# A change to a kernel

A Trainium2 kernel in raw Bass. Each change is traced through the code before it is run; then its result is given, and at the end why.

## The inputs

From the reference program:

~~~python
kernel_name = 'mk_hybrid_d1_jaxref_r4_18c4ee'
~~~

The reference program's inputs, by name, type and shape:

~~~text
L0_attn_a_x: float32 [16, 512, 256]
L0_attn_a_Wq: float32 [256, 256]
L0_attn_a_Wk: float32 [256, 256]
L0_attn_a_Wv: float32 [256, 256]
L0_attn_a_Wo: float32 [256, 256]
L0_attn_b_Wq: float32 [256, 256]
L0_attn_b_bq: float32 [256]
L0_attn_b_Wk: float32 [256, 256]
L0_attn_b_bk: float32 [256]
L0_attn_b_Wv: float32 [256, 256]
L0_attn_b_bv: float32 [256]
L0_attn_b_Wf: float32 [16, 256]
L0_attn_b_bf: float32 [16]
L0_attn_b_Wo: float32 [256, 256]
L0_attn_b_bo: float32 [256]
L0_ffn_router_w: float32 [64, 256]
L0_ffn_w_gate: float32 [64, 256, 192]
L0_ffn_w_up: float32 [64, 256, 192]
L0_ffn_w_down: float32 [64, 192, 256]
L0_ffn_ws_gate_up: float32 [256, 384]
L0_ffn_ws_down: float32 [192, 256]
~~~

## The kernel

This version passes the check below. Parts that the changes do not touch are left out, as marked.

~~~python
import math
import numpy as np
def wait(eng, sem, value):
    if not isinstance(value, int) or value > 0:
        eng.wait_ge(sem, value)
def passed_by(eng, passed):
    eng.sem_inc(passed, 1)
def walk(eng, total, trip, look_back, stages):
    deepest = max(lag for lag, _ in stages)
    lead = trip * -(-(deepest + look_back) // trip)
    def step(s, k, peeled):
        for lag, stage in stages:
            if not peeled or 0 <= s - lag < total:
                stage(s - lag, (k - lag) % trip)
    for s in range(lead):
        step(s, s % trip, True)
    with eng.Fori(lead // trip, total // trip) as i:
        for k in range(trip):
            step(i * trip + k, k, False)
    for s in range(total, total + deepest):
        step(s, s % trip, True)
def turns(n, k, trip):
    return n // trip if isinstance(n, int) else (n - k) // trip
Q_PARTS = (0, 0, 1, 1, 0, 2)
K_PARTS = (0, 1, 0, 1, 2, 0)
MAX_SLOTS = 3
LAYERS = 2
EDGE = 64
def operands(parts, q, k, b, f, slots):
    for tile, parts_of, half in ((q, Q_PARTS, 0), (k, K_PARTS, 2)):
        for slot in slots:
            src = parts[b, 4 * parts_of[slot] + half + f].rearrange("(g e d) t -> e d g t", e=2, d=16)
# ... lines 33 to 38 stand in the diff
    import concourse.bass as bass
# ... lines 40 to 46 stand in the diff
    SEQS = 16
    TILES = SEQS * TPB
    HALF = DK // 2
    with ExitStack() as ctx:
        def sb(name, shape, dt=fp32):
            return ctx.enter_context(nc.sbuf_tensor("a1_" + name, shape, dt))
        def pb(name, shape, dt=fp32):
            return ctx.enter_context(nc.psum_tensor("a1_" + name, shape, dt))
        def sem(name):
            return nc.alloc_semaphore("a1_" + name)
        w_rows = sb("w_rows", [P, 6, D])
        w_qk = sb("w_qk", [P, 2, 2 * D])
        w_v = sb("w_v", [P, 2, D])
        ident = const["ident_sb"]
# ... lines 61 to 69 left out
        shift = sb("shift", [P, TPB, 1])
        xn = sb("xn", [P, TPB, D])
        xnT = sb("xnT", [P, 2, 2, P])
        rot_cos = sb("rot_cos", [P, 2, 2 * D])
        rot_sin = sb("rot_sin", [P, 2, 2 * D])
        qk = sb("qk", [P, 2, 2 * D])
        v = sb("v", [P, 2, TPB, D])
        rest = sb("rest", [P, 2, 2 * D])
# ... lines 78 to 85 stand in the diff
        stats_done, mv_done, ve_done, rstd_done, xn_done = (sem(n) for n in ("stats_done", "mv_done", "ve_done", "rstd_done", "xn_done"))
        x_turned, xnT_done, qk_projected, v_projected, v_copied = (sem(n) for n in ("x_turned", "xnT_done", "qk_projected", "v_projected", "v_copied"))
# ... lines 88 to 94 stand in the diff
        def _(sp):
            sp.dma_start(ident[:], const["ident"]).then_inc(ident_in, 16)
            for i, w in enumerate((wq, wk, wv)):
                sp.dma_start(w_rows[:, 2 * i:2 * i + 2, :], w.rearrange("(c p) d -> p c d", p=P)).then_inc(w_in[i], 16)
            def load(n, k):
                j, u = k % TPB, k % 2
                wait(sp, xn_done, n - TRIP + 1)
# ... lines 102 to 105 left out
            def store_v(n, k):
                if k % TPB == TPB - 1:
                    sp.wait_ge(v_copied, n + 1)
                    first = (n - TPB + 1) * P
                    sp.dma_start(dram["v"][bass.ds(first, S), :].rearrange("(t p) d -> p t d", p=P), v[:, k // TPB]).then_inc(v_stored[k // TPB], 16)
            def store_parts(n, k):
                if k % TPB == TPB - 1:
                    sp.wait_ge(high_done, n + 1)
                    sp.wait_ge(mid_done, n + 1)
                    sp.wait_ge(low_done, n + 1)
                    sp.dma_start(dram["parts"][turns(n, k % TPB, TPB)].rearrange("g p t -> p g t"),
# ... lines 117 to 127 stand in the diff
        def _(pool):
# ... lines 129 to 134 stand in the diff
                nc.gpsimd.tensor_tensor(var_eps[:, u], mean_var[:, j, 1:2], eps[:], ALU.add).then_inc(ve_done, 1)
                pool.wait_ge(ve_done, n + 1)
                nc.gpsimd.tensor_tensor(rstd[:, j], var_eps[:, u], minus_half[:], ALU.pow).then_inc(rstd_done, 1)
            def split(n, k):
                j, u = k % TPB, k % 2
                pool.wait_ge(mid_done, n + 1)
                nc.gpsimd.tensor_tensor(parts[:, k // TPB, 2, :, j * P:(j + 1) * P], rest[:, u, :].rearrange("p (g t) -> p g t", g=4), parts[:, k // TPB, 1, :, j * P:(j + 1) * P],
                                        ALU.subtract).then_inc(low_done, 1)
            def rotated(n, k):
                j, u = k % TPB, k % 2
# ... lines 145 to 153 stand in the diff
                nc.vector.bn_stats(stats[:, u, :], xt[:, k, :]).then_inc(stats_done, 1)
                dve.wait_ge(stats_done, n + 1)
                wait(dve, xn_done, n - 3)
                passed_by(dve, dve_passed)
                nc.vector.bn_aggr(mean_var[:, j, :], stats[:, u, :]).then_inc(mv_done, 1)
            def centre(n, k):
# ... lines 160 to 162 left out
                nc.vector.tensor_scalar(shift[:, j], mean_var[:, j, 0:1], rstd[:, j], -1.0, ALU.mult, ALU.mult).then_inc(shift_done, 1)
            def rotate(n, k):
# ... lines 165 to 178 left out
            def remainder(n, k):
                j, u = k % TPB, k % 2
                dve.wait_ge(high_done, n + 1)
# ... lines 182 to 188 stand in the diff
                act.wait_ge(w_turned, i + 1)
                dst = w_qk[:, :, i * P:(i + 1) * P] if i < 4 else w_v[:, :, (i - 4) * P:(i - 3) * P]
                nc.scalar.activation(dst, ps_t[i % 2][:, 0:2, :], ACT.Copy).then_inc(w_copied, 1)
            def normalise(n, k):
# ... lines 193 to 195 left out
                nc.scalar.activation(xn[:, j, :], xt[:, k, :], ACT.Identity, bias=shift[:, j], scale=rstd[:, j]).then_inc(xn_done, 1)
            def evacuate_x(n, k):
# ... lines 198 to 200 left out
                nc.scalar.activation(xnT[:, u], ps_x[:], ACT.Copy).then_inc(xnT_done, 1)
                if isinstance(n, int) and n < len(ahead) / 2:
                    for held, source in ahead[2 * n:2 * n + 2]:
                        act.dma_start(held, source).then_inc(ahead_loaded, 16)
            def evacuate_v(n, k):
                j, u = k % TPB, k % 2
                act.wait_ge(v_projected, n + 1)
                if j == 0:
                    wait(act, v_stored[k // TPB], 16 * turns(n, k, TRIP))
                nc.scalar.activation(v[:, k // TPB, j, :], ps_v[u][:], ACT.Copy).then_inc(v_copied, 1)
            def high(n, k):
                j, u = k % TPB, k % 2
                act.wait_ge(qk_turned, n + 1)
                if j == 0:
                    wait(act, parts_stored[k // TPB], 16 * turns(n, k, TRIP))
                nc.scalar.activation(parts[:, k // TPB, 0, :, j * P:(j + 1) * P], ps_t[u][:], ACT.Copy).then_inc(high_done, 1)
            def middle(n, k):
                j, u = k % TPB, k % 2
                act.wait_ge(rest_done, n + 1)
                nc.scalar.activation(parts[:, k // TPB, 1, :, j * P:(j + 1) * P], rest[:, u, :].rearrange("p (g t) -> p g t", g=4), ACT.Copy).then_inc(mid_done, 1)
            walk(act, TILES, TRIP, TRIP, [(1, normalise), (7, middle), (2, evacuate_x), (3, evacuate_v), (5, high)])
            act.wait_ge(ahead_loaded, 16 * len(ahead))
        @block.tensor
        def _(pe):
# ... lines 225 to 233 left out
            def turn_x(n, k):
# ... lines 235 to 240 left out
            def project(n, k):
                j, u = k % TPB, k % 2
                pe.wait_ge(xnT_done, n + 1)
                wait(pe, rot_done, n - 1)
                for c in range(2):
                    last = nc.tensor.matmul(ps_qk[u][:], xnT[:, u, c, :], w_qk[:, c, :], start=c == 0, stop=c == 1)
                last.then_inc(qk_projected, 1)
                wait(pe, v_copied, n - 1)
                for c in range(2):
                    last = nc.tensor.matmul(ps_v[u][:], xnT[:, u, c, :], w_v[:, c, :], start=c == 0, stop=c == 1)
                last.then_inc(v_projected, 1)
            def turn_qk(n, k):
                j, u = k % TPB, k % 2
                pe.wait_ge(qk_done, n + 1)
                wait(pe, rest_done, n - 1)
# ... lines 256 to 262 stand in the diff
    from contextlib import ExitStack
    fp32, bf16 = mybir.dt.float32, mybir.dt.bfloat16
    ALU, ACT, AX = mybir.AluOpType, mybir.ActivationFunctionType, mybir.AxisListType
    P, D, H, DK, S = 128, 256, 16, 16, 512
    SEQS, QT = 16, S // P
    PAIRS = H // 2
    PERIOD = 2 * PAIRS
    TOTAL = SEQS * PAIRS
    HALF = H // 2
    VW = 2 * DK
    PART_ROWS = MAX_SLOTS * DK
# ... lines 274 to 284 stand in the diff
    M_RING, S_RING = 3, 4
# ... lines 286 to 292 stand in the diff
            return ctx.enter_context(nc.sbuf_tensor("a2_" + name, shape, dt))
        def pb(name, shape, dt=fp32):
            return ctx.enter_context(nc.psum_tensor("a2_" + name, shape, dt))
# ... lines 296 to 312 stand in the diff
        att = sb("att", [P, 2, QT, D])
        attT = sb("attT", [P, 2, 4, P])
        xo = sb("xo", [P, 2, 2, D])
# ... lines 316 to 331 stand in the diff
        class Pair:
            def __init__(self, base, k):
                self.base, self.k = base, k
# ... lines 335 to 339 left out
        def turn_of(table, per_period, name, step):
            if isinstance(step.base, int):
                return table.get((name, PERIOD * step.base + step.k), -1)
            first = table[name, PERIOD + step.k]
# ... lines 344 to 347 left out
        def s_turn(name, step):
            return turn_of(S_AT, S_PERIOD, name, step)
        def m_bank(name, step):
            s = step.k if not isinstance(step.base, int) else PERIOD * step.base + step.k
            return ps_m[M_AT[name, s if isinstance(step.base, int) else PERIOD + s] % M_RING]
# ... lines 353 to 358 stand in the diff
                for lag, stage in stages:
                    if peeled and not 0 <= PERIOD * base + k - lag < TOTAL:
                        continue
                    stage(Pair(base, k - lag), Pair(base, k))
# ... lines 363 to 371 left out
        def _(sp):
            def load_qk(b, u, f, slots, loaded):
                for to, source in operands(dram["parts"], qs[u], ks[u], b, f, slots):
                    sp.dma_start(to, source).then_inc(loaded[u][f], 16)
            def scores_read(seq, f):
                wait(sp, s_filled, s_turn("score7", seq.ahead(4 * f + 3 + L_S)) + 1)
            def load_m(seq, u, f):
                wait(sp, m_drained, m_turn("shift", seq.ahead(4 * f + 3 + L_TURN)) + 1)
                for r in range(2):
                    row, at = PART_ROWS + r, r * 4
# ... lines 382 to 414 stand in the diff
                for u in range(2):
                    sequence(Pair(i, u * PAIRS), 2 * i + u, u, False)
            for b in (SEQS - 2, SEQS - 1):
# ... lines 418 to 420 left out
            sp.dma_start(const["ahead_x"][:].rearrange("p (t d) -> p t d", d=D), x_rows(x_out, 0)).then_inc(const["ahead_loaded"], 16)
        @block.gpsimd
# ... lines 423 to 434 stand in the diff
            for u in range(2):
# ... lines 436 to 442 stand in the diff
                passed_by(pool, pool_passed)
                nc.gpsimd.tensor_copy(high[:], row_max[:, group % 2]).then_inc(high_set, 1)
                pool.wait_ge(high_set, quarter(n))
                passed_by(pool, pool_passed)
                nc.gpsimd.tensor_copy(high_low[:, :, :, 0, :], high[:]).then_inc(high_wide, 1)
# ... lines 448 to 454 stand in the diff
                passed_by(pool, pool_passed)
                for r in range(2):
                    row, at = EDGE + PART_ROWS + r, HALF + r * 4
                    pool.dma_start(qs[n.u][row:row + 1, f * 4:(f + 1) * 4, 1, :], m_parts[at:at + 4, f, :]).then_inc(m_odd_loaded[f], 16)
            def spread(n, step):
                if n.p != 0:
                    return
                pool.wait_ge(v_loaded, eighth(n, 16))
                wait(pool, pv_done, n.count(2, -2 * PAIRS))
                passed_by(pool, pool_passed)
# ... lines 465 to 470 stand in the diff
                return n.base * (PERIOD // PAIRS * per) + (n.k // PAIRS + 1) * per
            def store(q):
                def stage(n, step):
# ... lines 474 to 476 left out
                    row = n.base * (2 * S) + (n.k // PAIRS) * S + q * 2 * P
                    pool.dma_start(x_out[bass.ds(row, 2 * P), :].rearrange("(t p) d -> p t d", p=P), xo[:, q]).then_inc(stored[q], 16)
                return stage
            walk_pairs(pool, [(L_TURN, split), (L_TURN, load_odd), (L_S, spread), (L_OUT[0] + 1, store(0)), (L_OUT[1] + 1, store(1))])
        @block.tensor
# ... lines 482 to 492 stand in the diff
                    wait(pe, m_drained, m_turn(names[1], step) + 1 - M_RING)
                    for e in range(2):
                        rows = slice(EDGE * e, EDGE * e + PART_ROWS)
                        nc.tensor.matmul(m_bank(names[e], step)[:], qs[u][rows, n.p, 0, t * P:(t + 1) * P], ks[u][rows, n.p, 0, :],
# ... lines 497 to 503 stand in the diff
                bank = m_bank("shift", step)
                for t in range(QT):
                    last = nc.tensor.transpose(bank[0:2 * HALF, t * P:(t + 1) * P], high_low[:, t].rearrange("p e r g -> p (e r g)"), ident[:])
                last.then_inc(m_filled, 1)
            def scores(t):
                def stage(n, step):
                    u = n.u
# ... lines 511 to 518 stand in the diff
                    wait(pe, s_drained, s_turn(names[1], step) + 1 - S_RING)
                    for layer, shift_rows in ((0, 0), (1, 2)):
                        for e in range(2):
                            rows = slice(EDGE * e, EDGE * e + PART_ROWS + shift_rows)
# ... lines 523 to 527 left out
            def mix_values(second):
                def stage(n, step):
                    t = 2 * (n.k % 2) + second
                    group = n.k // 2
                    if t == 0:
# ... lines 533 to 538 stand in the diff
                        last = nc.tensor.matmul(ps_o[VW * j:VW * (j + 1), :], va[n.u][:, t, (h0 + j) * VW:(h0 + j + 1) * VW],
                                                probs[:, group % 2, j, t, :], start=t == 0, stop=t == QT - 1)
                    last.then_inc(pv_done, 1)
                return stage
            def turn_output(n, step):
# ... lines 544 to 546 left out
                pe.wait_ge(o_copied, n.base * (PERIOD // 2) + group + 1)
# ... lines 548 to 552 left out
            def turn_att(q):
                def stage(n, step):
# ... lines 555 to 559 left out
                    for t in range(2):
                        for c in range(2):
                            at = (2 * t + c) * P
# ... lines 563 to 565 left out
            def project(q):
# ... lines 567 to 577 left out
            walk_pairs(pe, [(0, max_products(0)), (L_S, scores(0)), (L_S, scores(1)), (0, max_products(1)),
                            (L_OTURN, turn_output), (L_MIX + 1, mix_values(1)), (L_TURN, turn_shift),
                            (0, max_products(2)), (L_S, scores(2)), (L_S, scores(3)), (0, max_products(3)),
                            (L_ATT[0], turn_att(0)), (L_ATT[1], turn_att(1)), (L_OUT[0], project(0)), (L_OUT[1], project(1)), (L_MIX, mix_values(0))])
        @block.vector
# ... lines 583 to 595 stand in the diff
                wait(dve, m_even_loaded[f], n.base * 64 + n.k // PAIRS * 32)
                wait(dve, m_odd_loaded[f], n.base * 64 + n.k // PAIRS * 32)
                nc.vector.tensor_copy(m_parts[:, f, :], m_bank("shift", step)[0:2 * HALF, :]).then_inc(m_drained, 1)
# ... lines 599 to 610 left out
            def residual(q):
                def stage(n, step):
# ... lines 613 to 615 left out
                    if q == 0:
                        dve.wait_ge(xr_loaded[n.u], n.base * 16 + n.k // PERIOD * 16 + 16)
                    wait(dve, stored[q], n.base * 32 + n.k // PAIRS * 16)
# ... lines 619 to 621 left out
            walk_pairs(dve, [(0, maxima(0)), (0, maxima(1)), (L_OTURN, normalise), (L_TURN, copy_shift), (0, maxima(2)), (0, maxima(3)),
                             (L_OUT[0], residual(0)), (L_OUT[1], residual(1))], unrolled=2)
# ... lines 624 to 637 stand in the diff
                    if j == 0:
                        wait(act, pv_done, n.count(2, t + 1 - 2 * QT))
                    name = f"score{i}"
                    act.wait_ge(s_filled, s_turn(name, step) + 1)
                    nc.scalar.activation(probs[:, group % 2, j, t, :], s_bank(name, step)[:], ACT.Exp, scale=DK ** -0.5).then_inc(s_drained, 1)
# ... lines 643 to 659 left out
def moe_front(nc, tag, dram, x_in, x_out, const):
# ... lines 661 to 663 left out
    ALU, ACT, AX = mybir.AluOpType, mybir.ActivationFunctionType, mybir.AxisListType
    P, D, T, E, SF, CAP = 128, 256, 8192, 64, 192, 128
    SR = SF - P
    TILES, TPR = T // P, 4
    ROUNDS, S = TILES // TPR, TPR * P
    XB, RB = 3, 4
    OWN, EARLY_BUFFERS, KEPT_BUFFERS = 4, 4, 4
# ... lines 671 to 676 left out
    EARLY = ROUNDS // 2
    COUNTED = ROUNDS + L_GATE
    ASSIGN = [COUNTED + k // 2 for k in range(GROUPS)]
# ... lines 680 to 682 left out
    with ExitStack() as ctx:
        def sb(name, shape, dt=fp32):
            return ctx.enter_context(nc.sbuf_tensor(f"{tag}f_" + name, shape, dt))
        def pb(name, shape, dt=fp32):
            return ctx.enter_context(nc.psum_tensor(f"{tag}f_" + name, shape, dt))
        def sem(name):
            return nc.alloc_semaphore(f"{tag}f_" + name)
        w_gu, w_d = const["ws_gate_up_sb"], const["ws_down_sb"]
        ident, rw_rows, spare_row = const["ident_sb"], const["rw_rows"], const["spare_row_sb"]
# ... lines 692 to 700 left out
        early, at = const["early"], 0
# ... lines 702 to 716 left out
        row = in_early("k t d", [RB, TPR, D + E])
# ... lines 718 to 723 left out
        total = sb("total", [P, 2, TPR, 1])
# ... lines 725 to 742 left out
        setup, w_turned, w_copied, pad_stored = (sem(n) for n in ("setup", "w_turned", "w_copied", "pad_stored"))
# ... lines 744 to 1076 left out
def moe_experts(nc, tag, dram, x_out, const):
# ... lines 1078 to 1081 left out
    ALU, ACT, AX = mybir.AluOpType, mybir.ActivationFunctionType, mybir.AxisListType
    P, D, T, E, F = 128, 256, 8192, 64, 192
    PAIRS, C = E // 2, 2
    CD = 2 * F // P
    HALF = P // 2
    DK, H, VF, TERMS, FAR, NO_EXP = 16, 16, 256 + 16, 3, -1e30, -1e4
# ... lines 1088 to 1091 left out
        def sb(name, shape, dt=fp32):
            return ctx.enter_context(nc.sbuf_tensor(f"{tag}e_" + name, shape, dt))
        def pb(name, shape, dt=fp32):
            return ctx.enter_context(nc.psum_tensor(f"{tag}e_" + name, shape, dt))
        def sem(name):
            return nc.alloc_semaphore(f"{tag}e_" + name)
        ident, spare_row = const["ident_sb"], const["spare_row_sb"]
# ... lines 1099 to 1126 left out
        (masks_done, w_turned, w_copied) = (sem(n) for n in ("masks_done", "w_turned", "w_copied"))
# ... lines 1128 to 1345 left out
def forget_attention(nc, x_in, x_out, const):
# ... lines 1347 to 1350 left out
    ALU, ACT, AX = mybir.AluOpType, mybir.ActivationFunctionType, mybir.AxisListType
    P, D, H, DK, B = 128, 256, 16, 16, 8
    STEPS, COLS, GROUPS = 16, 8, 64
    SG = 4
    VB = 12
    VW = 2 * DK
    VF = D + H
    ROWS, HALVES, PAIR = 4, 2, 2
# ... lines 1359 to 1363 left out
    with ExitStack() as ctx:
        def sb(name, shape, dt=fp32):
            return ctx.enter_context(nc.sbuf_tensor("b_" + name, shape, dt))
        def pb(name, shape, dt=fp32):
            return ctx.enter_context(nc.psum_tensor("b_" + name, shape, dt))
        def sem(name):
            return nc.alloc_semaphore("b_" + name)
# ... lines 1371 to 1373 left out
        ident = const["ident_sb"]
# ... lines 1375 to 1387 left out
        xnT = sb("xnT", [P, 2, 2, SG * P])
# ... lines 1389 to 1407 left out
        ps_s = [pb(f"ps_s{u}", [P, HALVES, PAIR * P]) for u in range(ROWS)]
        ps_o = pb("ps_o", [P, 4, P])
# ... lines 1410 to 1678 left out
def held_constants(nc, ctx, a):
    from concourse import mybir
    fp32 = mybir.dt.float32
    P, D, E, SF, STEPS = 128, 256, 64, 192, 16
    held, ahead = {}, []
    def hold(name, shape):
        held[name] = ctx.enter_context(nc.sbuf_tensor("held_" + name, shape, fp32))
        return held[name]
    def rows(w):
# ... lines 1688 to 1692 left out
    source = a["L0_ffn_ws_gate_up"].rearrange("(c p) (h f) -> p c h f", p=P, h=2)
# ... lines 1694 to 1709 left out
    for name, parts in (("b_vf", "vf"), ("b_o", "o")):
        tile, at = hold(name, [P, sum(a["L0_attn_b_b" + m].shape[0] for m in parts)]), 0
# ... lines 1712 to 1718 left out
    for name, n in (("b_first_rows", P), ("b_terms", D + STEPS + D)):
        held[name] = ctx.enter_context(nc.sbuf_tensor("held_" + name, [P, n], mybir.dt.bfloat16))
# ... lines 1721 to 1723 left out
def program(nc, a):
# ... lines 1725 to 1727 left out
    P, D, T, E, SEQS, S = 128, 256, 8192, 64, 16, 512
    SPARE, F = P, 192
    OWN, EARLY, KEPT = 4, 4, 4
    GU, WD, DOWN = 2 * 2 * 2 * F, 2 * 2 * D, 2 * F // P * D
    def scratch(name, shape, dt=fp32):
        return nc.dram_tensor(name, shape, dt).ap()
    split = {"parts": scratch("parts", (SEQS, 12, P, S), bf16), "v": scratch("v", (T, D))}
# ... lines 1735 to 1738 left out
    def mixture(tag, x_in, x_out, x_stored):
        with (nc.sbuf_tensor(tag + "_slots", [P, E], u32) as slots, nc.sbuf_tensor(tag + "_slots_f", [P, E], fp32) as slots_f,
              nc.sbuf_tensor(tag + "_own", [P, OWN * (GU + WD) - WD], fp32) as own, nc.sbuf_tensor(tag + "_early", [P, EARLY * (GU + WD)], fp32) as early,
              nc.sbuf_tensor(tag + "_kept", [P, KEPT * (GU + WD)], fp32) as kept):
            buffers = []
            for memory, n in ((own, OWN), (early, EARLY), (kept, KEPT)):
                for k in range(n):
                    at = k * (GU + WD) - (WD if memory is own and k > 0 else 0)
# ... lines 1747 to 1752 left out
            with nc.cleanup_on_exit():
                moe_experts(nc, tag, routed, x_out, const)
# ... lines 1755 to 1767 stand in the diff
                attention_mix(nc, split, x0, x1, attention)
        mixture("m1", x1, x2, [(landed, 16 * SEQS) for landed in landing["x1_stored"]])
# ... lines 1770 to 1775 left out
def constants():
    P, S, DK, T = 128, 512, 16, 8192
# ... lines 1778 to 1780 left out
    item = np.arange(T // P)
# ... lines 1782 to 1812 left out
~~~

## The check

Each version is built for the chip and then run in the instruction-level simulator with its race detector on. The run must end, and the outputs must be finite and agree with the reference within bounds. A version can fail by a data race, a semaphore race, a deadlock, NaN or inf, wrong values, a read of memory that it has not written, or a refusal by the build. The simulator fills memory that was never written with NaN and refuses most reads of bytes that still belong to an earlier tile. The race detector takes semaphore waits and drains, with what follows from them, as order. Queue order serves between TensorE's matmuls and transposes, except in the row-tile case below; on another engine it does not order a compute instruction's write after an earlier compute instruction's read, whatever the distance. It also counts as data races, when nothing orders them, two engines on one PSUM bank and 32-partition quadrant, reads included; two matmuls from different row tiles of one tiling mode into one bank and quadrant; and two Pool instructions in which different Q7 cores both read or both write the same 16 partitions, the cores being counted from each operand's start partition. A wait on an engine's compute instruction covers its earlier compute instructions. Most reads of SBUF or PSUM bytes last written under another tensor's name are refused, padding included.

## Change 1, to the kernel above

~~~diff
--- before.py
+++ after.py
@@ -33,6 +33,15 @@
             for e in range(2):
                 row = EDGE * e + slot % MAX_SLOTS * 16
                 yield tile[row:row + 16, f * 4:(f + 1) * 4, slot // MAX_SLOTS, :], src[e]
+EARLY_PAIRS = 5
+EARLY_AT, TAIL_AT = 24, 66
+SHIFT_AT = EARLY_AT + 16
+def early_item(s):
+    if EARLY_AT <= s < EARLY_AT + 16:
+        return s - EARLY_AT
+    if TAIL_AT <= s < TAIL_AT + 4 * (EARLY_PAIRS - 4):
+        return 16 + s - TAIL_AT
+    return None
 def first_operands(parts, q, k, b, f):
     return operands(parts, q, k, b, f, range(MAX_SLOTS))
 def attention_project(nc, dram, x_in, wq, wk, wv, const, ahead):
@@ -40,7 +49,7 @@
     from concourse import mybir
     from contextlib import ExitStack
     fp32, bf16 = mybir.dt.float32, mybir.dt.bfloat16
-    ALU, ACT = mybir.AluOpType, mybir.ActivationFunctionType
+    ALU, ACT, AX = mybir.AluOpType, mybir.ActivationFunctionType, mybir.AxisListType
     P, D, H, DK = 128, 256, 16, 16
     TPB, TRIP = 4, 8
     S = TPB * P
@@ -78,8 +87,13 @@
         parts = const["second"][:, 0:2 * 3 * 4 * S].rearrange("p (u k g t) -> p u k g t", u=2, k=3, g=4)
         ps_x = pb("ps_x", [P, 2, P])
         ps_qk = [pb(f"ps_qk{u}", [P, 2 * D]) for u in range(2)]
-        ps_v = [pb(f"ps_v{u}", [P, D]) for u in range(2)]
+        ps_v_bank = pb("ps_v", [P, 2, D])
+        ps_v = [ps_v_bank[:, u, :] for u in range(2)]
         ps_t = [pb(f"ps_t{u}", [P, 4, P]) for u in range(2)]
+        ps_e = [pb(f"ps_e{e}", [P, S]) for e in range(2)]
+        first_qs, first_ks = const["first_qs"], const["first_ks"]
+        row_max, high_max, high_low, m_parts = (const[n] for n in ("row_max", "high_max", "high_low", "m_parts"))
+        PART_ROWS, FILL_ROW, HEADS = MAX_SLOTS * DK, 32, H // 2
         ident_in, rope_in, w_in = sem("ident_in"), sem("rope_in"), [sem(f"w_in{i}") for i in range(3)]
         w_turned, w_copied, setup = sem("w_turned"), sem("w_copied"), sem("setup")
         x_loaded = [sem(f"x_loaded{k}") for k in range(TRIP)]
@@ -88,7 +102,9 @@
         rot_done, qk_done, qk_turned, high_done, rest_done, mid_done, low_done = (sem(n) for n in (
             "rot_done", "qk_done", "qk_turned", "high_done", "rest_done", "mid_done", "low_done"))
         v_stored, parts_stored = [sem(f"v_stored{u}") for u in range(2)], const["parts_stored"]
-        dve_passed, ahead_loaded, first_in = sem("dve_passed"), sem("ahead_loaded"), sem("first_in")
+        dve_passed, ahead_loaded, first_in = sem("dve_passed"), sem("ahead_loaded"), [sem(f"first_in{f}") for f in range(2)]
+        rows_set, early_filled, early_drained, pool_passed = (sem(n) for n in ("rows_set", "early_filled", "early_drained", "pool_passed"))
+        high_set, high_wide, low_set = (const[n] for n in ("high_set", "high_wide", "low_set"))
         shift_done = sem("shift_done")
         block = ctx.enter_context(nc.Block(no_gpsimd_drain=True))
         @block.sync
@@ -117,11 +133,26 @@
                                  parts[:, k // TPB].rearrange("p k g t -> p (k g) t")).then_inc(parts_stored[k // TPB], 16)
             def load_first(n, k):
                 if isinstance(n, int) and n in (5, 7):
+                    f = n // 2 - 2
                     sp.wait_ge(parts_stored[0], 16)
-                    for to, source in first_operands(dram["parts"], const["first_qs"], const["first_ks"], 0, n // 2 - 2):
-                        sp.dma_start(to, source).then_inc(first_in, 16)
-            walk(sp, TILES, TRIP, TRIP, [(0, load), (11, store_v), (14, store_parts), (14, load_first)])
-            sp.wait_ge(first_in, 16 * 24)
+                    for to, source in first_operands(dram["parts"], first_qs, first_ks, 0, f):
+                        sp.dma_start(to, source).then_inc(first_in[f], 16)
+                if isinstance(n, int) and n in (17, 19):
+                    f = n // 2 - 8
+                    sp.wait_ge(rows_set, 2)
+                    for to, source in operands(dram["parts"], first_qs, first_ks, 0, f, range(MAX_SLOTS, len(Q_PARTS))):
+                        sp.dma_start(to, source).then_inc(const["first_rest"][f], 16)
+            def load_shift(n, k):
+                if isinstance(n, int) and n == SHIFT_AT + 1:
+                    sp.wait_ge(early_drained, 33)
+                    for r in range(2):
+                        row, at = PART_ROWS + r, r * 4
+                        sp.dma_start(first_qs[row:row + 1, 0:4, 1, :], m_parts[at:at + 4, 0, :]).then_inc(const["m_even_loaded"][0], 16)
+            walk(sp, TILES, TRIP, 7 * TRIP - 14, [(0, load), (11, store_v), (14, store_parts), (14, load_first), (14, load_shift)])
+            for f in range(2):
+                sp.wait_ge(first_in[f], 16 * 12)
+                sp.wait_ge(const["first_rest"][f], 16 * 12)
+            sp.wait_ge(const["m_even_loaded"][0], 32)
             for s in range(2):
                 sp.wait_ge(v_stored[s], 16 * SEQS // 2)
         @block.gpsimd
@@ -129,6 +160,8 @@
             nc.gpsimd.memset(minus_half[:], -0.5).then_inc(setup, 1)
             nc.gpsimd.memset(eps[:], 1e-5).then_inc(setup, 1)
             pool.wait_ge(setup, 2)
+            nc.gpsimd.memset(first_ks[EDGE + FILL_ROW:2 * EDGE, :, 1, :], -1.0).then_inc(rows_set, 1)
+            pool.wait_ge(rows_set, 2)
             def inverse_deviation(n, k):
                 j, u = k % TPB, k % 2
                 pool.wait_ge(mv_done, n + 1)
@@ -145,9 +178,28 @@
                 pool.wait_ge(rot_done, n + 1)
                 wait(pool, qk_turned, n - 1)
                 nc.gpsimd.tensor_tensor(qk[:, u, :], rot_cos[:, u, :], rot_sin[:, u, :], ALU.add).then_inc(qk_done, 1)
-            walk(pool, TILES, TRIP, TRIP, [(0, inverse_deviation), (4, rotated), (7, split)])
+            def split_maxima(n, k):
+                if isinstance(n, int) and n == SHIFT_AT - 4:
+                    pool.wait_ge(early_drained, 32)
+                    passed_by(pool, pool_passed)
+                    nc.gpsimd.tensor_copy(high_max[:], row_max[:, 0]).then_inc(high_set, 1)
+                    pool.wait_ge(high_set, 1)
+                    passed_by(pool, pool_passed)
+                    nc.gpsimd.tensor_copy(high_low[:, :, :, 0, :], high_max[:]).then_inc(high_wide, 1)
+                    pool.wait_ge(high_wide, 1)
+                    nc.gpsimd.tensor_tensor(high_low[:, :, :, 1, :], row_max[:, 0], high_low[:, :, :, 0, :], ALU.subtract).then_inc(low_set, 1)
+            def load_shift(n, k):
+                if isinstance(n, int) and n == SHIFT_AT:
+                    pool.wait_ge(early_drained, 33)
+                    passed_by(pool, pool_passed)
+                    for r in range(2):
+                        row, at = EDGE + PART_ROWS + r, HEADS + r * 4
+                        pool.dma_start(first_qs[row:row + 1, 0:4, 1, :], m_parts[at:at + 4, 0, :]).then_inc(const["m_odd_loaded"][0], 16)
+            walk(pool, TILES, TRIP, 6 * TRIP - 7, [(0, inverse_deviation), (4, rotated), (7, split), (5, split_maxima), (7, load_shift)])
+            pool.wait_ge(const["m_odd_loaded"][0], 32)
         @block.vector
         def _(dve):
+            nc.vector.memset(first_ks[FILL_ROW:EDGE, :, 1, :], -1.0).then_inc(rows_set, 1)
             def statistics(n, k):
                 j, u = k % TPB, k % 2
                 dve.wait_ge(x_loaded[k], 16 * (turns(n, k, TRIP) + 1))
@@ -182,7 +234,18 @@
                 wait(dve, low_done, n - 1)
                 nc.vector.tensor_tensor(rest[:, u, :].rearrange("p (g t) -> p g t", g=4), ps_t[u][:], parts[:, k // TPB, 0, :, j * P:(j + 1) * P],
                                         ALU.subtract).then_inc(rest_done, 1)
-            walk(dve, TILES, TRIP, TRIP, [(0, statistics), (4, rotate), (6, remainder), (1, centre)])
+            def early_maxima(n, k):
+                item = early_item(n + 9) if isinstance(n, int) else None
+                if item is not None:
+                    p, t = divmod(item, 4)
+                    for e in range(2):
+                        dve.wait_ge(early_filled, 2 * item + e + 1 + (item >= 16))
+                        nc.vector.tensor_reduce(row_max[:, p // 4, t, e, p % 4:p % 4 + 1], ps_e[e][:], AX.X, ALU.max).then_inc(early_drained, 1)
+            def copy_shift(n, k):
+                if isinstance(n, int) and n == SHIFT_AT - 7:
+                    dve.wait_ge(early_filled, 33)
+                    nc.vector.tensor_copy(m_parts[:, 0, :], ps_e[0][0:2 * HEADS, :]).then_inc(early_drained, 1)
+            walk(dve, TILES, TRIP, 6 * TRIP - 9, [(0, statistics), (4, rotate), (6, remainder), (1, centre), (9, early_maxima), (9, copy_shift)])
         @block.scalar
         def _(act):
             for i in range(6):
@@ -256,7 +319,24 @@
                 for g in range(4):
                     last = nc.tensor.transpose(ps_t[u][:, g, :], qk[:, u, g * P:(g + 1) * P], ident[:])
                 last.then_inc(qk_turned, 1)
-            walk(pe, TILES, TRIP, TRIP, [(2, turn_x), (3, project), (5, turn_qk)])
+            def early_products(n, k):
+                item = early_item(n + 9) if isinstance(n, int) else None
+                if item is not None:
+                    p, t = divmod(item, 4)
+                    if t == 0:
+                        pe.wait_ge(first_in[p // 4], 16 * 12)
+                    wait(pe, early_drained, 2 * item + (item >= 16))
+                    for e in range(2):
+                        rows = slice(EDGE * e, EDGE * e + PART_ROWS)
+                        nc.tensor.matmul(ps_e[e][:], first_qs[rows, p, 0, t * P:(t + 1) * P], first_ks[rows, p, 0, :],
+                                         start=True, stop=True).then_inc(early_filled, 1)
+            def turn_shift(n, k):
+                if isinstance(n, int) and n == SHIFT_AT - 8:
+                    pe.wait_ge(low_set, 1)
+                    for t in range(TPB):
+                        last = nc.tensor.transpose(ps_e[0][0:2 * HEADS, t * P:(t + 1) * P], high_low[:, t].rearrange("p e r g -> p (e r g)"), ident[:])
+                    last.then_inc(early_filled, 1)
+            walk(pe, TILES, TRIP, 6 * TRIP - 9, [(2, turn_x), (3, project), (5, turn_qk), (9, early_products), (9, turn_shift)])
 def attention_mix(nc, dram, x_in, x_out, const):
     import concourse.bass as bass
     from concourse import mybir
@@ -274,11 +354,11 @@
     FILL_ROW = 32
     L_TURN, L_S, L_MIX, L_OCOPY, L_OTURN = 1, 5, 7, 8, 10
     L_ATT, L_OUT, L_STORE = (10, 12), (11, 13), 14
-    def turns_in_order(order, total):
+    def turns_in_order(order, total, done):
         at, n = {}, 0
         for s in range(total):
             for name, lag, every, phase in order:
-                if 0 <= s - lag < TOTAL and (s - lag) % every == phase:
+                if 0 <= s - lag < TOTAL and (s - lag) % every == phase and s - lag >= done.get(name, 0):
                     at[name, s] = n
                     n += 1
         return at
@@ -286,7 +366,8 @@
     M_ORDER = ([(f"max{i}", 0, 1, 0) for i in range(4)] + [("output", L_OTURN, 2, 1), ("shift", L_TURN, 4, 3)]
                + [(f"max{i}", 0, 1, 0) for i in range(4, 8)] + [(f"out{q}", L_OUT[q], PAIRS, PAIRS - 1) for q in range(2)])
     S_ORDER = [(f"score{i}", L_S, 1, 0) for i in range(8)] + [(f"att{q}", L_ATT[q], PAIRS, PAIRS - 1) for q in range(2)]
-    M_AT, S_AT = turns_in_order(M_ORDER, TOTAL + 16), turns_in_order(S_ORDER, TOTAL + 16)
+    EARLY_DONE = dict({f"max{i}": EARLY_PAIRS for i in range(8)}, shift=4)
+    M_AT, S_AT = turns_in_order(M_ORDER, TOTAL + 16, EARLY_DONE), turns_in_order(S_ORDER, TOTAL + 16, {})
     M_PERIOD, S_PERIOD = 2 * (8 * PAIRS + 2 + PAIRS // 2 + 2), 2 * (8 * PAIRS + 2)
     with ExitStack() as ctx:
         def sb(name, shape, dt=fp32):
@@ -296,17 +377,13 @@
         def sem(name):
             return nc.alloc_semaphore("a2_" + name)
         woT = sb("woT", [P, 2, D])
-        fill = sb("fill", [P, 1])
         ident, wo_rows = const["ident_sb"], const["wo_rows"]
         qs = [const["first_qs"], const["second"][:, 0:H * S].rearrange("p (g l t) -> p g l t", g=PAIRS, l=LAYERS)]
         ks = [const["first_ks"], const["second"][:, H * S:].rearrange("p (g l t) -> p g l t", g=PAIRS, l=LAYERS)]
         vs = sb("vs", [P, QT, D])
         va = [sb(f"va{u}", [P, QT, H * VW]) for u in range(2)]
         xr = [sb(f"xr{u}", [P, QT, D]) for u in range(2)]
-        row_max = sb("row_max", [P, 2, QT, 2, 4])
-        high = sb("high", [P, QT, 2, 4], bf16)
-        high_low = sb("high_low", [P, QT, 2, 2, 4])
-        m_parts = sb("m_parts", [2 * HALF, 2, S], bf16)
+        row_max, high, high_low, m_parts = (const[n] for n in ("row_max", "high_max", "high_low", "m_parts"))
         probs = sb("probs", [P, 2, 4, QT, S])
         o_sb = sb("o_sb", [P, 2, S])
         rden = sb("rden", [P, 2, QT, 4])
@@ -316,16 +393,16 @@
         ps_m = [pb(f"ps_m{u}", [P, S]) for u in range(M_RING)]
         ps_s = [pb(f"ps_s{u}", [P, S]) for u in range(S_RING)]
         ps_o = pb("ps_o", [P, S])
-        w_turned, w_copied, fill_set = sem("w_turned"), sem("w_copied"), sem("fill_set")
-        rows_set = [sem(f"rows_set{u}") for u in range(2)]
+        w_turned, w_copied = sem("w_turned"), sem("w_copied")
+        rows_set = sem("rows_set")
         va_zeroed, va_ones = sem("va_zeroed"), sem("va_ones")
         first_loaded = [[sem(f"first_loaded{u}{f}") for f in range(2)] for u in range(2)]
-        rest_loaded = [[sem(f"rest_loaded{u}{f}") for f in range(2)] for u in range(2)]
+        rest_loaded = [const["first_rest"], [sem(f"rest_loaded1{f}") for f in range(2)]]
         v_loaded, va_done, pool_passed = sem("v_loaded"), sem("va_done"), sem("pool_passed")
         xr_loaded = [sem(f"xr_loaded{u}") for u in range(2)]
-        m_even_loaded, m_odd_loaded = ([sem(f"m_{e}_loaded{f}") for f in range(2)] for e in ("even", "odd"))
+        m_even_loaded, m_odd_loaded = const["m_even_loaded"], const["m_odd_loaded"]
         m_filled, m_drained, s_filled, s_drained = sem("m_filled"), sem("m_drained"), sem("s_filled"), sem("s_drained")
-        high_set, high_wide, low_set = sem("high_set"), sem("high_wide"), sem("low_set")
+        high_set, high_wide, low_set = (const[n] for n in ("high_set", "high_wide", "low_set"))
         pv_done, o_copied, rden_done = sem("pv_done"), sem("o_copied"), sem("rden_done")
         stored = const["x1_stored"]
         block = ctx.enter_context(nc.Block(no_gpsimd_drain=True))
@@ -353,6 +430,10 @@
         def s_bank(name, step):
             s = step.k if not isinstance(step.base, int) else PERIOD * step.base + step.k
             return ps_s[S_AT[name, s if isinstance(step.base, int) else PERIOD + s] % S_RING]
+        def shifted_early(n):
+            return isinstance(n.base, int) and n.base == 0 and n.k == 3
+        def reduced_early(n):
+            return isinstance(n.base, int) and n.base == 0 and n.k < EARLY_PAIRS
         def walk_pairs(eng, stages, unrolled=1):
             deepest = max(lag for lag, _ in stages)
             def step(base, k, peeled):
@@ -382,33 +463,32 @@
                     sp.dma_start(qs[u][row:row + 1, f * 4:(f + 1) * 4, 1, :], m_parts[at:at + 4, f, :]).then_inc(m_even_loaded[f], 16)
             def sequence(seq, b, u, last):
                 before = seq.ahead(-PAIRS)
-                first = isinstance(b, int) and b == 0
-                if first:
+                if isinstance(b, int) and b == 0:
+                    sp.dma_start(vs[:], x_rows(dram["v"], b)).then_inc(v_loaded, 16)
+                    for k in range(2):
+                        sp.wait_ge(const["parts_stored"][k], 16 * SEQS // 2)
+                    for f in range(2):
+                        load_qk(b + 1, 1 - u, f, range(MAX_SLOTS), first_loaded)
+                    sp.wait_ge(rows_set, 2)
+                    for f in range(2):
+                        load_qk(b + 1, 1 - u, f, range(MAX_SLOTS, len(Q_PARTS)), rest_loaded)
+                else:
+                    if not last:
+                        scores_read(before, 0)
+                        load_qk(b + 1, 1 - u, 0, range(MAX_SLOTS), first_loaded)
+                        load_qk(b + 1, 1 - u, 0, range(MAX_SLOTS, len(Q_PARTS)), rest_loaded)
                     load_m(seq, u, 0)
-                if not last:
-                    scores_read(before, 0)
-                    load_qk(b + 1, 1 - u, 0, range(MAX_SLOTS), first_loaded)
-                    if first:
-                        sp.wait_ge(rows_set[1], 2)
-                    load_qk(b + 1, 1 - u, 0, range(MAX_SLOTS, len(Q_PARTS)), rest_loaded)
-                if not first:
-                    load_m(seq, u, 0)
-                wait(sp, va_done, b)
-                sp.dma_start(vs[:], x_rows(dram["v"], b)).then_inc(v_loaded, 16)
-                if not last:
-                    scores_read(before, 1)
-                    load_qk(b + 1, 1 - u, 1, range(MAX_SLOTS), first_loaded)
-                    load_qk(b + 1, 1 - u, 1, range(MAX_SLOTS, len(Q_PARTS)), rest_loaded)
+                    wait(sp, va_done, b)
+                    sp.dma_start(vs[:], x_rows(dram["v"], b)).then_inc(v_loaded, 16)
+                    if not last:
+                        scores_read(before, 1)
+                        load_qk(b + 1, 1 - u, 1, range(MAX_SLOTS), first_loaded)
+                        load_qk(b + 1, 1 - u, 1, range(MAX_SLOTS, len(Q_PARTS)), rest_loaded)
                 load_m(seq, u, 1)
                 wait(sp, m_drained, m_turn("out1", before.ahead(-1 + L_OUT[1])) + 1)
                 sp.dma_start(xr[u][:], x_rows(x_in, b)).then_inc(xr_loaded[u], 16)
             def x_rows(t, b):
                 return t[bass.ds(b * S, S), :].rearrange("(t p) d -> p t d", p=P)
-            sp.wait_ge(rows_set[0], 2)
-            for f in range(2):
-                load_qk(0, 0, f, range(MAX_SLOTS, len(Q_PARTS)), rest_loaded)
-            for u in range(2):
-                sp.wait_ge(const["parts_stored"][u], 16 * SEQS // 2)
             for b in range(4):
                 sequence(Pair(b // 2, b % 2 * PAIRS), b, b % 2, False)
             with sp.Fori(2, SEQS // 2 - 1) as i:
@@ -423,12 +503,6 @@
         def _(pool):
             def heads_of(u):
                 return va[u][:].rearrange("p t (h w) -> p t h w", w=VW)
-            nc.gpsimd.memset(fill[:], -1.0).then_inc(fill_set, 1)
-            pool.wait_ge(fill_set, 1)
-            for e in range(2):
-                at = slice(EDGE * e + FILL_ROW, EDGE * (e + 1))
-                nc.gpsimd.memset(ks[0][at, :, 1, :], -1.0).then_inc(rows_set[0], 1)
-            pool.wait_ge(rows_set[0], 2)
             for u in range(2):
                 nc.gpsimd.memset(va[u][:], 0.0).then_inc(va_zeroed, 1)
             pool.wait_ge(va_zeroed, 2)
@@ -436,7 +510,7 @@
                 nc.gpsimd.memset(heads_of(u)[:, :, :, DK:DK + 1], 1.0).then_inc(va_ones, 1)
             pool.wait_ge(va_ones, 2)
             def split(n, step):
-                if n.k % 4 != 3:
+                if n.k % 4 != 3 or shifted_early(n):
                     return
                 group = n.k // 4
                 pool.wait_ge(m_drained, m_turn("max7", n) + 1)
@@ -448,7 +522,7 @@
                 pool.wait_ge(high_wide, quarter(n))
                 nc.gpsimd.tensor_tensor(high_low[:, :, :, 1, :], row_max[:, group % 2], high_low[:, :, :, 0, :], ALU.subtract).then_inc(low_set, 1)
             def load_odd(n, step):
-                if n.k % 4 != 3:
+                if n.k % 4 != 3 or shifted_early(n):
                     return
                 f = n.p // 4
                 pool.wait_ge(m_drained, m_turn("shift", step) + 1)
@@ -465,6 +539,13 @@
                 for t in range(QT):
                     last = nc.gpsimd.tensor_copy(heads_of(n.u)[:, t, :, 0:DK], vs[:, t, :].rearrange("p (h d) -> p h d", d=DK))
                 last.then_inc(va_done, 1)
+                if isinstance(n.base, int) and n.base == 0 and n.k == 0:
+                    for k in range(2):
+                        pool.wait_ge(const["parts_stored"][k], 16 * SEQS // 2)
+                    pool.wait_ge(va_done, 1)
+                    for e in range(2):
+                        nc.gpsimd.memset(ks[1][EDGE * e + FILL_ROW:EDGE * (e + 1), :, 1, :], -1.0).then_inc(rows_set, 1)
+                    pool.wait_ge(rows_set, 2)
             def quarter(n):
                 return n.base * (PERIOD // 4) + n.k // 4 + 1
             def eighth(n, per):
@@ -482,11 +563,13 @@
         def _(pe):
             for c in range(2):
                 for i in range(2):
-                    last = nc.tensor.transpose(ps_s[0][:, (2 * c + i) * P:(2 * c + i + 1) * P], wo_rows[:, i, c * P:(c + 1) * P], ident[:])
+                    last = nc.tensor.transpose(ps_o[:, (2 * c + i) * P:(2 * c + i + 1) * P], wo_rows[:, i, c * P:(c + 1) * P], ident[:])
             last.then_inc(w_turned, 1)
             def max_products(t):
                 def stage(n, step):
                     u = n.u
+                    if reduced_early(n):
+                        return
                     if n.p % 4 == 0 and t == 0:
                         wait(pe, first_loaded[u][n.p // 4], 16 * 4 * MAX_SLOTS * (n.base + u))
                     names = [f"max{2 * t + e}" for e in range(2)]
@@ -497,7 +580,7 @@
                                          start=True, stop=True).then_inc(m_filled, 1)
                 return stage
             def turn_shift(n, step):
-                if n.p % 4 != 3:
+                if n.p % 4 != 3 or shifted_early(n):
                     return
                 pe.wait_ge(low_set, n.base * (PERIOD // 4) + n.k // 4 + 1)
                 wait(pe, m_drained, m_turn("shift", step) + 1 - M_RING)
@@ -511,8 +594,8 @@
                     if n.p % 4 == 0 and t == 0:
                         f = n.p // 4
                         pe.wait_ge(rest_loaded[u][f], 16 * 4 * (len(Q_PARTS) - MAX_SLOTS) * (n.base + n.k // PERIOD + 1))
-                        pe.wait_ge(rows_set[u], 2)
-                        pe.wait_ge(w_copied, 1)
+                        if u == 1:
+                            pe.wait_ge(rows_set, 2)
                         pe.wait_ge(m_even_loaded[f], n.base * 64 + n.k // PAIRS * 32 + 32)
                         pe.wait_ge(m_odd_loaded[f], n.base * 64 + n.k // PAIRS * 32 + 32)
                     names = [f"score{2 * t + e}" for e in range(2)]
@@ -533,6 +616,7 @@
                         pe.wait_ge(s_drained, s_turn("score7", n.ahead(1 + L_S)) + 1)
                         wait(pe, o_copied, n.base * (PERIOD // 2) + group)
                         if n.p == 0:
+                            pe.wait_ge(w_copied, 1)
                             pe.wait_ge(va_done, n.base * 2 + n.k // PAIRS + 1)
                     h0 = 4 * (n.p // 2)
                     for j in range(4):
@@ -583,13 +667,15 @@
         def _(dve):
             def maxima(t):
                 def stage(n, step):
+                    if reduced_early(n):
+                        return
                     for e in range(2):
                         name = f"max{2 * t + e}"
                         dve.wait_ge(m_filled, m_turn(name, step) + 1)
                         nc.vector.tensor_reduce(row_max[:, n.k // 4 % 2, t, e, n.p % 4:n.p % 4 + 1], m_bank(name, step)[:], AX.X, ALU.max).then_inc(m_drained, 1)
                 return stage
             def copy_shift(n, step):
-                if n.p % 4 != 3:
+                if n.p % 4 != 3 or shifted_early(n):
                     return
                 f = n.p // 4
                 dve.wait_ge(m_filled, m_turn("shift", step) + 1)
@@ -624,14 +710,7 @@
         @block.scalar
         def _(act):
             act.wait_ge(w_turned, 1)
-            nc.scalar.activation(woT[:], ps_s[0][:].rearrange("p (c a) -> p c a", c=2), ACT.Copy).then_inc(w_copied, 1)
-            act.wait_ge(fill_set, 1)
-            for k in range(2):
-                act.wait_ge(const["parts_stored"][k], 16 * SEQS // 2)
-            for e in range(2):
-                at = slice(EDGE * e + FILL_ROW, EDGE * (e + 1))
-                source = fill[at, :].rearrange("p (g t) -> p g t", g=1).to_broadcast([EDGE - FILL_ROW, PAIRS, S])
-                nc.scalar.activation(ks[1][at, :, 1, :], source, ACT.Copy).then_inc(rows_set[1], 1)
+            nc.scalar.activation(woT[:], ps_o[:].rearrange("p (c a) -> p c a", c=2), ACT.Copy).then_inc(w_copied, 1)
             def exponentials(i):
                 def stage(n, step):
                     group, j, t = n.k // 2, 2 * (n.k % 2) + i % 2, i // 2
@@ -1755,13 +1834,17 @@
     with nc.cleanup_on_exit(), ExitStack() as ctx:
         held, ahead = held_constants(nc, ctx, a)
         landing = {name: [nc.alloc_semaphore(f"{name}{k}") for k in range(2)] for name in (
-            "parts_stored", "x1_stored", "m1_shared_stored", "m2_shared_stored")}
+            "parts_stored", "first_rest", "m_even_loaded", "m_odd_loaded", "x1_stored", "m1_shared_stored", "m2_shared_stored")}
         landing["x3_stored"] = [nc.alloc_semaphore(f"x3_stored{k}") for k in range(8)]
+        landing.update((name, nc.alloc_semaphore(name)) for name in ("high_set", "high_wide", "low_set"))
         landing["ahead_loaded"] = nc.alloc_semaphore("ahead_loaded")
         ahead_x = landing["ahead_x"] = ctx.enter_context(nc.sbuf_tensor("ahead_x", [P, WD], fp32))
         with (nc.sbuf_tensor("first_qs", [P, 8, LAYERS, S], bf16) as first_qs, nc.sbuf_tensor("first_ks", [P, 8, LAYERS, S], bf16) as first_ks,
-              nc.sbuf_tensor("second", [P, 2 * 16 * S], bf16) as second):
-            attention = dict(held, **landing, first_qs=first_qs, first_ks=first_ks, second=second)
+              nc.sbuf_tensor("second", [P, 2 * 16 * S], bf16) as second,
+              nc.sbuf_tensor("row_max", [P, 2, 4, 2, 4], fp32) as row_max, nc.sbuf_tensor("high_max", [P, 4, 2, 4], bf16) as high_max,
+              nc.sbuf_tensor("high_low", [P, 4, 2, 2, 4], fp32) as high_low, nc.sbuf_tensor("m_parts", [16, 2, S], bf16) as m_parts):
+            attention = dict(held, **landing, first_qs=first_qs, first_ks=first_ks, second=second,
+                             row_max=row_max, high_max=high_max, high_low=high_low, m_parts=m_parts)
             with nc.cleanup_on_exit():
                 attention_project(nc, split, x0, a["L0_attn_a_Wq"], a["L0_attn_a_Wk"], a["L0_attn_a_Wv"], dict(a, **attention), ahead)
             with nc.cleanup_on_exit():
~~~

### Trace

1. Hunks in order.
- H1: `early_item`: s 24..39 gives items 0..15, s 66..69 gives items 16..19; `SHIFT_AT` = 40.
- H2: adds `AX`.
- H3: `ps_v` becomes two halves of one tensor `[P, 2, D]`; new `ps_e[0..1]` `[P, S]`; shared `row_max`, `high_max`, `high_low`, `m_parts`.
- H4: `first_in` split per f; new `rows_set`, `early_filled`, `early_drained`, `pool_passed`.
- H5: sync loads layer-1 operands at n 17, 19, the even shift rows at n 41; longer peel.
- H6: Pool memsets `first_ks[96:128]`, waits `rows_set` 2.
- H7: Pool `split_maxima`, `load_shift`; DVE memsets `first_ks[32:64]`.
- H8, H9: DVE `early_maxima`, `copy_shift`; PE `early_products`, `turn_shift`.
- H10, H11: `M_AT` skips max turns of pairs 0..4 and the first shift.
- H12, H13: `fill` goes; tensors and semaphores come from `const`.
- H14: `shifted_early`, `reduced_early`.
- H15: sync order for sequence 0 rewritten.
- H16 to H19: `ks[0]` fill removed, `ks[1]` fill moved into Pool `spread`.
- H20 to H26: `wo` transposes move to `ps_o`; `w_copied` wait moves to `mix_values`; skips; the ACT fill removed.
- H27: allocations in `program`.

2. PSUM space in `attention_project`. `ps_x` 1 KiB, `ps_qk` 2 x 2 KiB, `ps_v` 2 KiB, `ps_t` 2 x 2 KiB, `ps_e` 2 x 2 KiB. With `ps_x` taking a whole bank this is 8 banks; packed it is 15 KiB. Either fits 16 KiB. The merge of `ps_v` is what makes room for `ps_e`.

3. The merged `ps_v`. `[P, 2, D]` fp32 is 2 x 256 x 4 = 2048 bytes per partition. `ps_v[0]` is bytes 0..1023 and `ps_v[1]` bytes 1024..2047, on all 128 partitions: one bank in size, both halves in it. Before, these were two tensors. The Trainium skill, PSUM — Partial Sum Buffer, states that two engines on the same bank and quadrant collide even at different addresses, and that guarding must go by bank. Question: is PE's write of one half ordered against ACT's read of the other?

4. Writer, PE `project(n)`: `wait(pe, v_copied, n - 1)`, then matmuls into `ps_v[u]`, `then_inc(v_projected, 1)`. Reader, ACT `evacuate_v(n)`: `act.wait_ge(v_projected, n + 1)`, copy from `ps_v[u]`, `then_inc(v_copied, 1)`. `v_copied` ≥ n−1 covers evacuations 0..n−2 only.
- n=0: PE writes half 0. ACT waits `v_projected` 1, reads half 0.
- n=1: `wait(pe, v_copied, 0)` emits nothing; PE writes half 1 while `evacuate_v(0)` may be reading half 0.
- n=30: waits `v_copied` 29 (evacuation 28); evacuation 29 reads half 1 uncovered.
- n=63: waits 62; evacuation 62 uncovered.

5. Does another wait close it through ACT's queue? `project(n)` opens with `pe.wait_ge(xnT_done, n + 1)`, which is `evacuate_x(n)`. ACT's stage list is `(1, normalise), (7, middle), (2, evacuate_x), (3, evacuate_v), (5, high)`. At step s: `evacuate_x(s-2)`, then `evacuate_v(s-3)`. So `evacuate_x(n)` and `evacuate_v(n-1)` share step n+2, with `evacuate_x(n)` first. A wait on `evacuate_x(n)` covers earlier ACT instructions, thus `evacuate_v(n-2)` of step n+1, and not `evacuate_v(n-1)`, which follows it.

6. Other waits PE has passed before `project(n)` at its step n+3. `turn_x(n+1)` comes first in that step; its lines are left out. It turns `xn` of tile n+1, made by `normalise(n+1)` at ACT step n+2, which is first in that step and so also before `evacuate_v(n-1)`. For the single `ps_x` it can need `evacuate_x(n)`, the same instruction as in step 5. A wait for later ACT work is not shown. `rot_done` ≥ n−1 is DVE `rotate(n-2)`, which rests on PE's `qk_projected`. `turn_qk(n-3)` at step n+2 waits `rest_done` ≥ n−4, `remainder(n-5)`, which waited for `high(n-5)` at ACT step n, earlier still. In the other direction, `evacuate_v(n-1)` waits `v_projected` ≥ n, that is `project(n-1)` only. The v matmuls of `project(n)` and the copy of `evacuate_v(n-1)` are unordered, on one bank and all four quadrants, from n=1 on.

7. Accumulation flags in the shared bank. Each group is `start=c == 0` then `stop=c == 1`, back to back on PE. The `start` of one half clears bits and not data for the other, whose group is closed. Values are unharmed by the flags.

8. Early counts. Lag 9, so `n + 9` is the step. Items 0..15 raise `early_filled` to 32. PE lead: 8·ceil((9+39)/8) = 48, steps 24..39 peeled; tail steps 64..72 hold 66..69 with n 57..60. `turn_shift` has n=32, step 41, waits `low_set` 1, gives 33. Pool `split_maxima` n=36, step 41, waits `early_drained` 32. DVE `copy_shift` n=33, step 42, waits 33, gives `early_drained` 33. Item 16: PE waits 2·16+1 = 33; DVE waits 34, 35. The counts agree. Pool lead 48 holds step 47 for `load_shift` (n=40); sync lead 56 holds step 55 (n=41).

9. Cycle between PE step 41 and Pool step 41? Pool before it needs `rotated(37)`: `qk_turned` 36 (PE step 40), `rot_done` 38 (DVE step 41, `project(37)` at PE step 40), and `split(34)` needs `middle(34)` at ACT step 41, `remainder(34)` at DVE step 40. `inverse_deviation(41)` needs DVE statistics at step 41. All precede PE's `turn_shift`; no cycle in the printed lines.

10. `ps_e` reuse. The two matmuls come from row tiles 0 and 64 into different tensors. `turn_shift` overwrites `ps_e[0]` after `low_set`, which follows `early_drained` 32. Item 0 waits `first_in[0]` 192 = 12 DMAs x 16. Sync issues them at step 19 after `parts_stored[0]` 16, which needs only tiles 0..3.

11. Fill rows. Layer-1 loads write rows 32..47 and 96..111 over the memsets; `sp.wait_ge(rows_set, 2)` orders them. Both memsets start at partition 32 or 96 with 32 partitions. The shift rows 48, 49, 112, 113 of `first_qs` lie apart from the operand rows.

12. `attention_mix`. `high_set`, `high_wide`, `low_set` carry 1 and `m_even_loaded[0]`, `m_odd_loaded[0]` carry 32, matching the skipped first group; `rest_loaded[0]` carries 192. `ps_o` is first written by `mix_values` at `n.p == 0` after `w_copied` 1. The `ks[1]` fill waits both `parts_stored` at 128. `maxima` for pair 5 writes `row_max[:, 1]` beside pair 4's column from the earlier block. The tail of `turn_of` is left out, so the periodic turn numbers cannot be checked in full; `PERIOD + k` lies past the skipped turns, where the pattern is regular.

13. Weighing. Space fits, the early semaphores agree, and no deadlock shows. The fault of steps 3 to 6 is certain on every schedule, since the detector counts ordering and not timing, and it is met at tile 1 of the first block, before any other new code but the memsets. Forecast: a PSUM bank conflict between `project(1)`'s write of `ps_v[1]` and `evacuate_v(0)`'s read of `ps_v[0]`, reported as a data race.

Verdict before the run: it fails with a data race (chance of passing: 5 in 100).

### Result

The version failed with a data race.

~~~text
PsumBankConflict: PSUM bank conflict (core 0): Activation READ(a1_ps_v) and the earlier PE WRITE(a1_ps_v) both use PSUM bank 3, partitions 0-31, and nothing orders them: the earlier instruction is PE instruction #26 and engine Activation is only synchronized with PE instructions through #20.
Prior Instruction I-2392 :  PE Matmult out=[dt.float32@a1_ps_v_set+256:[[512, 128], [1, 256]]] in=[dt.float32@a1_w_v_set+256:[[512, 128], [1, 256]], dt.float32@a1_xnT_set+384:[[512, 128], [1, 128]]] start_tensor_calc=False stop_tensor_calc=True tile_size=(128, 128) tile_position=(0, 0)  update:S[a1_v_projected]++1
Current Instruction I-2002 : ACT Activation wait:S[a1_v_projected]>=1 out=[dt.float32@a1_v_set:[[2048, 128], [1, 256]]] in=[dt.float32@a1_ps_v_set:[[512, 128], [1, 256]], 0, 1, 0] func=ActivationFunctionType.Copy  update:S[a1_v_copied]++1
~~~

## Trying a fix

Steps 3 to 6 found it: PE instruction #26, the matmul at `a1_ps_v_set+256`, is `project(1)` closing its v group; ACT's read at `a1_ps_v_set` after `S[a1_v_projected]>=1` is `evacuate_v(0)`. One bank for both halves needs `v_copied` at n before the v matmuls of `project(n)`.

~~~diff
--- before.py
+++ after.py
@@ -309,5 +309,5 @@
                     last = nc.tensor.matmul(ps_qk[u][:], xnT[:, u, c, :], w_qk[:, c, :], start=c == 0, stop=c == 1)
                 last.then_inc(qk_projected, 1)
-                wait(pe, v_copied, n - 1)
+                wait(pe, v_copied, n)
                 for c in range(2):
                     last = nc.tensor.matmul(ps_v[u][:], xnT[:, u, c, :], w_v[:, c, :], start=c == 0, stop=c == 1)
~~~

`v_copied` at n places `evacuate_v(n-1)` before `project(n)`, and `v_projected` at n + 1 already orders the other direction. At PE step n + 3 the new wait needs ACT step n + 2, whose printed needs are earlier; a v store for tile 8m at sync step 8m + 6 asks only for older tiles. PSUM stays at eight banks. The main risk is a second fault in the early maxima or the rewritten start of `attention_mix`, hidden so far. Chance of passing: 72 in 100.

The patched version passed the check.

The run confirms that `wait(pe, v_copied, n)` orders every pair on the shared bank, and that the early counts and the new start of `attention_mix` hold in the simulator; the patched version was not run on a chip. It is a cure. It gives up the overlap of `project(n)`'s v matmuls with `evacuate_v(n-1)`, so the second half of `ps_v` now allows no overlap of these two.

## Why change 1 failed

The deciding rule is in the Trainium skill, PSUM — Partial Sum Buffer: two engines on one bank and quadrant collide even at different addresses.

The same waits stand in the passing kernel, protected there by `pb(f"ps_v{u}", [P, D])`: two tensors, likely in separate banks.

A chip would be harmed whenever the accesses overlap (not run): the same page gives a `PSUM_COLLISION` error and wrong read data.

The trace in hindsight. Steps 3 to 6 decided it, and the n=1 line of step 4 is the reported pair.

Step 13's forecast names that pair and the class. Two side statements are false, and neither bears on the verdict. Step 1 counts one hunk too many: the diff has 26, so its "H20 to H26" are hunks 20 to 25 and its "H27" is hunk 26. Step 12 says that `ps_o` is first written by `mix_values`, but the transposes of `wo_rows` write it before that; the wait on `w_copied` does stand before the first write by `mix_values`.

Step 6 rested on the left-out waits of `turn_x`; the message settles that none orders the pair. Step 12 rested on the left-out tail of `turn_of`; the patched version differs only in the value of one wait, so its pass settles that doubt and the counts of steps 8 to 11 for the simulator. Step 2's fit is settled, since the build went through. The trace named no second fault.

To carry over. When a change packs two alternating PSUM buffers into one 2 KiB bank on the same quadrants, recheck the order by bank and quadrant: the matmul into one half and the copy out of the other half must be ordered, by their own wait or by another that covers the earlier of the two, so a look-back of `n - 1` alone no longer suffices.
